# Weight staging and start-up order of the DLRM kernel: larger weight loads into overlaid buffers, four PSUM banks for the weight transposes, weight work moved behind the first chunk's gram work

A Trainium2 kernel in raw Bass, reviewed for correctness before it was run.

## The reference

~~~python
import numpy as np
import jax
import jax.numpy as jnp
def _softmax(x, axis=-1):
    return jax.nn.softmax(x, axis=axis)
def _gelu(x):
    return jax.nn.gelu(x, approximate=True)
def _silu(x):
    return jax.nn.silu(x)
def _sigmoid(x):
    return jax.nn.sigmoid(x)
def _layernorm(x, axis=-1, eps=1e-05):
    m = jnp.mean(x, axis=axis, keepdims=True)
    v = jnp.var(x, axis=axis, keepdims=True)
    return (x - m) / jnp.sqrt(v + eps)
def _scatter_add(tgt, idx, src, axis=0):
    return tgt.at[idx].add(src)
def _segment_sum(src, seg, n):
    return jax.ops.segment_sum(src, seg, n)
kernel_name = 'mk_rec_standalone_d1_rec_r8_69cc1f'
def setup_inputs(seed: int=0):
    np.random.seed(seed)
    _w = jnp.asarray
    def _rec_inputs():
        import jax
        import jax.numpy as jnp
        _rk = jax.random.key(seed)
        r_bottom_output = -0.000185639 + 0.999941 * jax.random.normal(jax.random.fold_in(_rk, 1), (2048, 27, 128), jnp.float32)
        r_bottom_mlp_output = -1.39393e-06 + 0.999914 * jax.random.normal(jax.random.fold_in(_rk, 2), (2048, 128), jnp.float32)
        return (r_bottom_output, r_bottom_mlp_output)
    r_bottom_output, r_bottom_mlp_output = _rec_inputs()
    def _L0_rec_setup():
        import jax, jax.numpy as jnp
        import numpy as np
        B, F, D = (4096, 27, 128)
        NUM_PAIRS = F * (F - 1) // 2
        NUM_INTER = D + NUM_PAIRS + 1
        MLP_SIZES = [1024, 1024, 512, 256]
        OUT_DIM = 1
        _TRIL_I, _TRIL_J = np.tril_indices(F, -1)
        def _interact(bottom_output, bottom_mlp_output):
            dots = jnp.einsum('bfd,bgd->bfg', bottom_output, bottom_output)
            pairs = dots[:, _TRIL_I, _TRIL_J]
            pad = jnp.zeros((bottom_mlp_output.shape[0], 1), bottom_mlp_output.dtype)
            return jnp.concatenate([bottom_mlp_output, pairs, pad], axis=1)
        key = jax.random.key(seed)
        ks = jax.random.split(key, 16)
        inp = {'bottom_output': jax.random.normal(ks[0], (B, F, D), jnp.float32), 'bottom_mlp_output': jax.random.normal(ks[1], (B, D), jnp.float32)}
        dims = [NUM_INTER] + MLP_SIZES
        k = 2
        for li in range(len(MLP_SIZES)):
            fan_in, fan_out = (dims[li], dims[li + 1])
            w = jax.random.normal(ks[k], (fan_out, fan_in), jnp.float32) / np.sqrt(fan_in)
            if li == 0:
                w = w.at[:, -1].set(0.0)
            inp[f'w{li}'] = w
            inp[f'b{li}'] = jnp.zeros((fan_out,), jnp.float32)
            k += 1
        inp['w_out'] = jax.random.normal(ks[k], (OUT_DIM, MLP_SIZES[-1]), jnp.float32) / np.sqrt(MLP_SIZES[-1])
        inp['b_out'] = jnp.zeros((OUT_DIM,), jnp.float32)
        return inp
    _L0_rec_all = _L0_rec_setup()
    _L0_rec_in = {k: v for k, v in _L0_rec_all.items() if k in ('w0', 'b0', 'w1', 'b1', 'w2', 'b2', 'w3', 'b3', 'w_out', 'b_out')}
    del _L0_rec_all
    return {'r_bottom_output': r_bottom_output, 'r_bottom_mlp_output': r_bottom_mlp_output, 'L0_rec_w0': _L0_rec_in['w0'], 'L0_rec_b0': _L0_rec_in['b0'], 'L0_rec_w1': _L0_rec_in['w1'], 'L0_rec_b1': _L0_rec_in['b1'], 'L0_rec_w2': _L0_rec_in['w2'], 'L0_rec_b2': _L0_rec_in['b2'], 'L0_rec_w3': _L0_rec_in['w3'], 'L0_rec_b3': _L0_rec_in['b3'], 'L0_rec_w_out': _L0_rec_in['w_out'], 'L0_rec_b_out': _L0_rec_in['b_out']}
def reference(r_bottom_output, r_bottom_mlp_output, L0_rec_w0, L0_rec_b0, L0_rec_w1, L0_rec_b1, L0_rec_w2, L0_rec_b2, L0_rec_w3, L0_rec_b3, L0_rec_w_out, L0_rec_b_out):
    import jax
    import jax.numpy as jnp
    def _L0_rec_ref(bottom_output, bottom_mlp_output, w0, b0, w1, b1, w2, b2, w3, b3, w_out, b_out):
        import jax, jax.numpy as jnp
        import numpy as np
        B, F, D = (4096, 27, 128)
        NUM_PAIRS = F * (F - 1) // 2
        NUM_INTER = D + NUM_PAIRS + 1
        MLP_SIZES = [1024, 1024, 512, 256]
        OUT_DIM = 1
        _TRIL_I, _TRIL_J = np.tril_indices(F, -1)
        def _interact(bottom_output, bottom_mlp_output):
            dots = jnp.einsum('bfd,bgd->bfg', bottom_output, bottom_output)
            pairs = dots[:, _TRIL_I, _TRIL_J]
            pad = jnp.zeros((bottom_mlp_output.shape[0], 1), bottom_mlp_output.dtype)
            return jnp.concatenate([bottom_mlp_output, pairs, pad], axis=1)
        x = _interact(bottom_output, bottom_mlp_output)
        for w, b in ((w0, b0), (w1, b1), (w2, b2), (w3, b3)):
            x = jax.nn.relu(x @ w.T + b)
        return x @ w_out.T + b_out
    y = _L0_rec_ref(r_bottom_output, r_bottom_mlp_output, L0_rec_w0, L0_rec_b0, L0_rec_w1, L0_rec_b1, L0_rec_w2, L0_rec_b2, L0_rec_w3, L0_rec_b3, L0_rec_w_out, L0_rec_b_out)
    return y
_drawn_inputs = setup_inputs
def setup_inputs(seed=0):
    import zlib
    import numpy as np
    out = dict(_drawn_inputs(seed))
    spreads = {'L0_rec_b0': (0.0, 0.8),
     'L0_rec_b1': (0.0, 0.8),
     'L0_rec_b2': (0.0, 0.761),
     'L0_rec_b3': (0.0, 0.678)}
    factors = {}
    for name, (base, spread) in spreads.items():
        noise = np.random.default_rng([zlib.crc32(name.encode()), seed]).standard_normal(out[name].shape)
        drawn = base * np.exp(spread * noise) if base else spread * noise
        out[name] = jnp.asarray(drawn.astype(out[name].dtype))
    for name, factor in factors.items():
        out[name] = (out[name] * factor).astype(out[name].dtype)
    return out
~~~

## The kernel before

This version passed the check below.

~~~python
from contextlib import ExitStack
import concourse.bass as bass
from concourse import mybir
F32 = mybir.dt.float32
F32R = mybir.dt.float32r
ALU = mybir.AluOpType
ACT = mybir.ActivationFunctionType
BATCH, FEATS, DIM = 2048, 27, 128
PAIRS = FEATS * (FEATS - 1) // 2
LAYERS = [(DIM + PAIRS + 1, 1024), (1024, 1024), (1024, 512), (512, 256)]
P = 128
CHUNK = 256
CHUNKS = BATCH // CHUNK
GROUP = 4
RUN = CHUNK // GROUP
GROUP_ROWS = GROUP * FEATS
QUAD = 32
UNIT_GROUPS = 4
UNIT_COLS = UNIT_GROUPS * GROUP_ROWS
UNITS = RUN // UNIT_GROUPS
LOAD_UNITS = 2
LOADS = UNITS // LOAD_UNITS
K_TILES = [-(-k // P) for k, _ in LAYERS]
M_TILES = [m // P for _, m in LAYERS]
TILE0 = [sum(K_TILES[j] * M_TILES[j] for j in range(n)) for n in range(5)]
K_LAST = LAYERS[0][0] - 3 * P
W0_GROUPS = TILE0[1] // 4
W_GROUPS = TILE0[4] // 4 + 1
RING = 4
RING_LOADS = 8 + 4 + 1
SLOTS = 24
OUT_SLOT, MLP_SLOT = 1, 21
FIRST_SLOT = [None, 9, 17, 22]
SPLITS = SLOTS - 1
ACC_RING, TURN_RING, GRAM_RING = 4, 2, 1
GRAM_BANKS = 2
XT_RING, XT_LAG = 4, 2
assert ACC_RING + TURN_RING + GRAM_RING * GRAM_BANKS == 8 and SLOTS % ACC_RING == 0
HOOK = 9
def slot_of(layer, m):
    if layer == 0:
        return m if m == 0 else m + 1
    return FIRST_SLOT[layer] + m
def split_of(slot):
    return slot if slot <= OUT_SLOT else slot - 1
def gather_pieces():
    out = []
    for f in range(1, FEATS):
        g = 0
        while g < f:
            p = f * (f - 1) // 2 + g
            n = min(f - g, P - p % P)
            out.append((f, g, g + n, p // P, p % P))
            g += n
    return out
PIECES = gather_pieces()
def chunk_steps(gram):
    steps, done, unit = [], 0, 0
    def hook():
        nonlocal unit
        if gram and unit < UNITS + XT_LAG:
            if unit < UNITS:
                steps.append(("turn", unit))
            if unit >= XT_LAG:
                steps.append(("gram", unit - XT_LAG))
            unit += 1
    for layer in range(4):
        if layer == 3 and gram:
            steps.append(("mlp",))
            steps.append(("pairs",))
        for m in range(M_TILES[layer]):
            k = 0
            while k < K_TILES[layer]:
                n = K_TILES[layer] - k
                if layer < 2:
                    n = min(n, (HOOK - done % HOOK) // 3)
                steps.append(("mm", layer, m, k, k + n))
                k += n
                done += 3 * n
                if layer < 2 and done % HOOK == 0:
                    hook()
            if layer == 0 and m == 0:
                steps.append(("out",))
    return steps
def dlrm_program(nc, x, x_mlp, w0, b0, w1, b1, w2, b2, w3, b3, w_out, b_out, y):
    weights = [w0, w1, w2, w3]
    biases = [b0, b1, b2, b3]
    with ExitStack() as ctx:
        def sb(name, shape, dt=F32):
            return ctx.enter_context(nc.sbuf_tensor(name, shape, dt))
        def sem(name):
            return ctx.enter_context(nc.semaphore(name))
        def shared(*specs):
            with ExitStack() as inner:
                return [inner.enter_context(nc.sbuf_tensor(n, s, F32)) for n, s in specs]
        w_hi = sb("w_hi", [P, TILE0[4] * P], F32R)
        w_lo = sb("w_lo", [P, TILE0[4] * P], F32R)
        x0 = sb("x0", [P, 4, 2, CHUNK], F32R)
        stage_w0, stage_small = shared(("stage_w0", [P, 8, LAYERS[0][0]]), ("stage_small", [P, P]))
        h_a = sb("h_a", [P, 8, 2, CHUNK], F32R)
        stage, = shared(("stage", [P, RING, 1024]))
        h_b = sb("h_b", [P, 8, 2, CHUNK], F32R)
        rows = sb("rows", [P, 2, LOAD_UNITS * UNIT_GROUPS, DIM])
        mlp_rows = sb("mlp_rows", [P, 2, P])
        xt = sb("xt", [P, XT_RING, UNIT_GROUPS, 2, GROUP * QUAD], F32R)
        parts = sb("parts", [P, 2, 2, UNIT_GROUPS, QUAD])
        low_t = sb("low_t", [P, UNIT_GROUPS, QUAD])
        grams = sb("grams", [P, FEATS, RUN])
        pairs = sb("pairs", [P, 3, CHUNK])
        ident = sb("ident", [P, P])
        h_full = sb("h_full", [P, 2, CHUNK])
        y_row = sb("y_row", [1, CHUNK])
        small_t = sb("small_t", [P, 24])
        wout_hi = sb("wout_hi", [P, 2], F32R)
        wout_lo = sb("wout_lo", [P, 2], F32R)
        bout = sb("bout", [1, 1])
        acc = ctx.enter_context(nc.psum_tensor("acc", [P, ACC_RING, 512], F32))
        turned_ps = ctx.enter_context(nc.psum_tensor("turned_ps", [P, TURN_RING, 512], F32))
        gram_ps = ctx.enter_context(nc.psum_tensor("gram_ps", [P, GRAM_RING * GRAM_BANKS, 512], F32))
        small_loaded = sem("small_loaded")
        w0_loaded = [sem(f"w0_loaded{i}") for i in range(2)]
        stage_loaded = [sem(f"stage_loaded{i}") for i in range(RING)]
        rows_loaded = [sem(f"rows_loaded{i}") for i in range(2)]
        mlp_loaded = sem("mlp_loaded")
        ident_ready = sem("ident_ready")
        pairs_zeroed = sem("pairs_zeroed")
        xt_zeroed = sem("xt_zeroed")
        parts_zeroed = sem("parts_zeroed")
        w_turned = sem("w_turned")
        w_hi_done = sem("w_hi_done")
        w_done = sem("w_done")
        turned = sem("turned")
        xt_hi_done = sem("xt_hi_done")
        xt_done = sem("xt_done")
        gram_done = sem("gram_done")
        parts_done = sem("parts_done")
        low_turned = sem("low_turned")
        sum_done = sem("sum_done")
        grams_done = sem("grams_done")
        spilled = sem("spilled")
        gathered = sem("gathered")
        pairs_hi_done = sem("pairs_hi_done")
        pairs_done = sem("pairs_done")
        filled = sem("filled")
        drained = sem("drained")
        high_done = sem("high_done")
        split_done = sem("split_done")
        y_stored = sem("y_stored")
        x_view = x.rearrange("(c n j s) f d -> c n (s f) j d", n=LOADS, j=LOAD_UNITS * UNIT_GROUPS, s=GROUP)
        mlp_view = x_mlp.rearrange("(c t p) d -> c p t d", t=2, p=P)
        y_view = y.rearrange("(c n) o -> c o n", n=CHUNK)
        blocks = nc.dram_tensor("blocks", (FEATS, FEATS, CHUNK), F32).ap()
        def missing(c, slot):
            return 1 if isinstance(c, int) and c == CHUNKS - 1 and slot > MLP_SLOT else 0
        def slot_count(c, slot):
            return c * SLOTS + slot + 2 - missing(c, slot)
        def before_in_acc(c, slot):
            return slot_count(c, slot - ACC_RING) if slot >= ACC_RING else slot_count(c - 1, slot - ACC_RING + SLOTS)
        def split_count(c, slot):
            return c * SPLITS + split_of(slot) + 2 - missing(c, slot)
        def acc_slot(slot):
            return acc[:, slot % ACC_RING, 0:CHUNK]
        def out_tile(layer, m):
            if layer == 1:
                return h_b, m
            return h_a, m + (4 if layer == 3 else 0)
        def in_tile(layer, k, part):
            kk = K_LAST if layer == 0 and k == 3 else P
            src = x0 if layer == 0 else h_b if layer == 2 else h_a
            return src[0:kk, k, part, :]
        def weight(part, layer, m, k):
            kk = K_LAST if layer == 0 and k == 3 else P
            t = TILE0[layer] + m * K_TILES[layer] + k
            return part[0:kk, t * P:(t + 1) * P]
        def out_count(c):
            return slot_count(c + 1, OUT_SLOT) - (2 if isinstance(c, int) and c == CHUNKS - 1 else 0)
        def tile_of_group(g):
            return 4 * (g if g < W0_GROUPS else g - 1)
        def cols(ap):
            return ap.rearrange("p (s i) -> p s i", s=GROUP)
        def by_sample(ap):
            return ap.rearrange("p (i s) -> p s i", s=GROUP)
        block = ctx.enter_context(nc.Block())
        @block.sync
        def _(sp):
            def load_rows(d, n):
                if isinstance(d, int) and d == 0 and n < 2:
                    pass
                else:
                    sp.wait_ge(turned, d * UNITS + (n - 1) * LOAD_UNITS)
                sp.dma_start(rows[0:GROUP_ROWS, n % 2], x_view[d, n]).then_inc(rows_loaded[n % 2], 16)
            def load_stage(n):
                if n >= RING:
                    sp.wait_ge(w_turned, W0_GROUPS + 1 + 2 * (n - RING + 1))
                if n < 12:
                    w, m = (w1, n) if n < 8 else (w2, n - 8)
                    sp.dma_start(stage[:, n % RING, :], w[m * P:(m + 1) * P, :]).then_inc(stage_loaded[n % RING], 16)
                else:
                    sp.dma_start(stage[:, n % RING, :].rearrange("p (m k) -> p m k", m=2),
                                 w3.rearrange("(m p) k -> p m k", p=P)).then_inc(stage_loaded[n % RING], 16)
            def gather(d):
                if isinstance(d, int) and d == 0:
                    sp.wait_ge(pairs_zeroed, 1)
                sp.wait_ge(grams_done, d * UNITS + UNITS)
                for s in range(GROUP):
                    sp.dma_start(blocks[:, :, s * RUN:(s + 1) * RUN],
                                 grams[QUAD * s:QUAD * s + FEATS, :, :]).then_inc(spilled, 16)
                sp.wait_ge(spilled, (d + 1) * GROUP * 16)
                for f, g0, g1, tile, p0 in PIECES:
                    sp.dma_start(pairs[p0:p0 + g1 - g0, tile], blocks[f, g0:g1]).then_inc(gathered, 16)
            def load_mlp(d):
                sp.dma_start(mlp_rows[:, :, :], mlp_view[d]).then_inc(mlp_loaded, 16)
            def store_y(c):
                sp.wait_ge(drained, out_count(c))
                sp.dma_start(y_view[c], y_row[:, :]).then_inc(y_stored, 16)
            def chunk(c):
                sp.wait_ge(filled, 1 if isinstance(c, int) and c == 0 else slot_count(c - 1, MLP_SLOT))
                load_mlp(c + 1)
                for n in range(2, LOADS):
                    load_rows(c + 1, n)
                    if n == 4 and not (isinstance(c, int) and c == 0):
                        store_y(c - 1)
                gather(c + 1)
                if not (isinstance(c, int) and c == CHUNKS - 2):
                    for n in range(2):
                        load_rows(c + 2, n)
            w0_view = w0.rearrange("(m p) k -> p m k", p=P)
            for i in range(2):
                sp.dma_start(stage_w0[:, 4 * i:4 * i + 4, :], w0_view[:, 4 * i:4 * i + 4]).then_inc(w0_loaded[i], 16)
                load_rows(0, i)
            load_mlp(0)
            r = 0
            for b, m in zip(biases + [w_out], M_TILES + [2]):
                src = b.rearrange("o (m p) -> (o m) p", p=P) if b is w_out else b.rearrange("(m p) -> m p", p=P)
                sp.dma_start(stage_small[r:r + m, :], src).then_inc(small_loaded, 16)
                r += m
            sp.dma_start(bout[:, :], b_out.rearrange("(o n) -> o n", o=1)).then_inc(small_loaded, 16)
            for n in range(RING_LOADS - 1):
                load_stage(n)
                if n + 2 < LOADS:
                    load_rows(0, n + 2)
            gather(0)
            load_stage(RING_LOADS - 1)
            for n in range(2):
                load_rows(1, n)
            chunk(0)
            with sp.Fori(1, CHUNKS - 2) as c:
                chunk(c)
            chunk(CHUNKS - 2)
            store_y(CHUNKS - 2)
            store_y(CHUNKS - 1)
            sp.wait_ge(y_stored, 16 * CHUNKS)
        @block.gpsimd
        def _(pool):
            nc.gpsimd.memset(ident[:], 0.0).then_inc(ident_ready, 1)
            pool.wait_ge(ident_ready, 1)
            nc.gpsimd.affine_select(out=ident[:], in_=ident[:], compare_op=ALU.not_equal, fill=1.0, base=0,
                                    pattern=[[-1, P]], channel_multiplier=1).then_inc(ident_ready, 1)
            nc.gpsimd.memset(pairs[:], 0.0).then_inc(pairs_zeroed, 1)
        @block.tensor
        def _(pe):
            def turn_weights(g):
                bank = g % 2
                if g >= 2:
                    pe.wait_ge(w_done, g - 1)
                if g < W0_GROUPS:
                    if g % 4 == 0:
                        pe.wait_ge(w0_loaded[g // 4], 16)
                    for k in range(4):
                        kk = K_LAST if k == 3 else P
                        last = nc.tensor.transpose(acc[0:kk, bank, k * P:(k + 1) * P],
                                                   stage_w0[:, g, k * P:k * P + kk], ident[:])
                elif g == W0_GROUPS:
                    pe.wait_ge(small_loaded, 6 * 16)
                    last = nc.tensor.transpose(acc[:, bank, 0:24], stage_small[0:24, :], ident[0:24, 0:24])
                else:
                    n, part = (g - W0_GROUPS - 1) // 2, (g - W0_GROUPS - 1) % 2
                    if part == 0:
                        pe.wait_ge(stage_loaded[n % RING], 16 * (n // RING + 1))
                    for k in range(4):
                        at = (4 * part + k) * P
                        last = nc.tensor.transpose(acc[:, bank, k * P:(k + 1) * P],
                                                   stage[:, n % RING, at:at + P], ident[:])
                last.then_inc(w_turned, 1)
            def turn(d, u):
                n = u // LOAD_UNITS
                if u % LOAD_UNITS == 0:
                    pe.wait_ge(rows_loaded[n % 2], (d * (LOADS // 2) + n // 2 + 1) * 16)
                if not (isinstance(d, int) and d == 0 and u < TURN_RING):
                    pe.wait_ge(xt_done, d * UNITS + u + 1 - TURN_RING)
                for j in range(UNIT_GROUPS):
                    last = nc.tensor.transpose(turned_ps[:, u % TURN_RING, j * GROUP_ROWS:(j + 1) * GROUP_ROWS],
                                               rows[0:GROUP_ROWS, n % 2, u % LOAD_UNITS * UNIT_GROUPS + j, :],
                                               ident[0:GROUP_ROWS, 0:GROUP_ROWS])
                last.then_inc(turned, 1)
            def gram(d, u):
                pe.wait_ge(xt_done, d * UNITS + u + 1)
                if not (isinstance(d, int) and d == 0 and u < GRAM_RING):
                    pe.wait_ge(parts_done, d * UNITS + u + 1 - GRAM_RING)
                for j in range(UNIT_GROUPS):
                    at = j % 2 * 2 * P
                    last = nc.tensor.matmul(gram_ps[:, u % GRAM_RING * GRAM_BANKS + j // 2, at:at + 2 * P], xt[:, u % XT_RING, j, 0, :],
                                            xt[:, u % XT_RING, j].rearrange("p h n -> p (h n)"), start=True, stop=True)
                last.then_inc(gram_done, 1)
            def turn_mlp(slot):
                for t in range(2):
                    last = nc.tensor.transpose(acc_slot(slot)[:, t * P:(t + 1) * P], mlp_rows[:, t, :], ident[:])
                return last
            def products(c, layer, m, k0, k1):
                slot = slot_of(layer, m)
                if k0 == 0:
                    if isinstance(c, int) and c == 0 and slot < ACC_RING - 1:
                        pe.wait_ge(w_done, W_GROUPS)
                    else:
                        pe.wait_ge(drained, before_in_acc(c, slot))
                if layer == 0 and m == 0:
                    if k0 == 0:
                        pe.wait_ge(pairs_done, c + 1)
                        pe.wait_ge(split_done, 1 if isinstance(c, int) and c == 0 else split_count(c - 1, MLP_SLOT))
                for k in range(k0, k1):
                    if layer > 0 and m == 0:
                        pe.wait_ge(split_done, split_count(c, slot_of(layer - 1, k)))
                    for n, (wp, xp) in enumerate(((w_hi, 0), (w_hi, 1), (w_lo, 0))):
                        last = nc.tensor.matmul(acc_slot(slot), weight(wp, layer, m, k), in_tile(layer, k, xp),
                                                start=(k == 0 and n == 0), stop=(k == K_TILES[layer] - 1 and n == 2))
                if k1 == K_TILES[layer]:
                    last.then_inc(filled, 2 if isinstance(c, int) and c == 0 and slot == 0 else 1)
            def out_row(c):
                pe.wait_ge(split_done, split_count(c, slot_of(3, 1)))
                pe.wait_ge(drained, before_in_acc(c + 1, OUT_SLOT))
                for k in range(2):
                    for n, (wp, xp) in enumerate(((wout_hi, 0), (wout_hi, 1), (wout_lo, 0))):
                        last = nc.tensor.matmul(acc_slot(OUT_SLOT)[0:1], wp[:, k:k + 1], h_a[:, 4 + k, xp, :],
                                                start=(k == 0 and n == 0), stop=(k == 1 and n == 2))
                last.then_inc(filled, 1)
            def chunk(c):
                ends = isinstance(c, int) and c == CHUNKS - 1
                for step in chunk_steps(not ends):
                    if step[0] == "mm":
                        products(c, *step[1:])
                    elif step[0] == "turn":
                        turn(c + 1, step[1])
                    elif step[0] == "gram":
                        gram(c + 1, step[1])
                    elif step[0] == "out" and not (isinstance(c, int) and c == 0):
                        out_row(c - 1)
                    elif step[0] == "mlp":
                        pe.wait_ge(mlp_loaded, (c + 2) * 16)
                        pe.wait_ge(drained, before_in_acc(c, MLP_SLOT))
                        turn_mlp(MLP_SLOT).then_inc(filled, 1)
            pe.wait_ge(ident_ready, 2)
            for g in range(W0_GROUPS + 1):
                turn_weights(g)
            for u in range(UNITS + XT_LAG):
                if u < UNITS:
                    turn(0, u)
                    turn_weights(W0_GROUPS + 1 + u)
                if u >= XT_LAG:
                    gram(0, u - XT_LAG)
            for g in range(W0_GROUPS + 1 + UNITS, W_GROUPS):
                turn_weights(g)
            pe.wait_ge(w_done, W_GROUPS)
            pe.wait_ge(mlp_loaded, 16)
            turn_mlp(SLOTS - 1).then_inc(filled, 1)
            chunk(0)
            with pe.Fori(1, CHUNKS - 1) as c:
                chunk(c)
            chunk(CHUNKS - 1)
            out_row(CHUNKS - 1)
        @block.scalar
        def _(act):
            def weights_hi(g):
                act.wait_ge(w_turned, g + 1)
                t = tile_of_group(g)
                if g == W0_GROUPS:
                    nc.scalar.activation(small_t[:], acc[:, g % 2, 0:24], ACT.Copy)
                    last = nc.scalar.activation(wout_hi[:], acc[:, g % 2, 22:24], ACT.Copy)
                elif g < W0_GROUPS:
                    nc.scalar.activation(w_hi[:, t * P:(t + 3) * P], acc[:, g % 2, 0:3 * P], ACT.Copy)
                    last = nc.scalar.activation(w_hi[0:K_LAST, (t + 3) * P:(t + 4) * P],
                                                acc[0:K_LAST, g % 2, 3 * P:4 * P], ACT.Copy)
                else:
                    last = nc.scalar.activation(w_hi[:, t * P:(t + 4) * P], acc[:, g % 2, :], ACT.Copy)
                last.then_inc(w_hi_done, 1)
            def turned_hi(d, u):
                act.wait_ge(turned, d * UNITS + u + 1)
                if isinstance(d, int) and d == 0 and u < XT_RING:
                    act.wait_ge(xt_zeroed, 1)
                else:
                    act.wait_ge(gram_done, d * UNITS + u + 1 - XT_RING)
                nc.scalar.activation(
                    xt[:, u % XT_RING, :, 0, :].rearrange("p j (s f) -> p j s f", s=GROUP)[:, :, :, 0:FEATS],
                    turned_ps[:, u % TURN_RING, 0:UNIT_COLS].rearrange("p (j s f) -> p j s f", s=GROUP, f=FEATS),
                    ACT.Copy).then_inc(xt_hi_done, 1)
            def gram_parts(d, u):
                act.wait_ge(gram_done, d * UNITS + u + 1)
                if not (isinstance(d, int) and d == 0 and u < 2):
                    act.wait_ge(grams_done, d * UNITS + u - 1)
                else:
                    act.wait_ge(parts_zeroed, 1)
                b = u % GRAM_RING * GRAM_BANKS
                for s in range(GROUP):
                    quad = slice(QUAD * s, QUAD * s + FEATS)
                    last = nc.scalar.activation(
                        parts[quad, u % 2, :, :, 0:FEATS],
                        gram_ps[quad, b:b + GRAM_BANKS, :].rearrange("p a (b h n) -> p h (a b) n", h=2, n=P)[
                            :, :, :, QUAD * s:QUAD * s + FEATS], ACT.Copy)
                last.then_inc(parts_done, 1)
            def drain(c, slot, full, src, func, **kw):
                act.wait_ge(filled, slot_count(c, slot))
                if slot == 2 or slot > 3:
                    act.wait_ge(split_done, split_count(c, slot - 2))
                elif slot == 3 and isinstance(c, int) and c == 0:
                    act.wait_ge(split_done, 1)
                elif not (isinstance(c, int) and c == 0):
                    act.wait_ge(split_done, split_count(c - 1, SLOTS - 2 if slot == 0 else SLOTS - 1))
                nc.scalar.activation(full, src, func, **kw).then_inc(
                    drained, 2 if isinstance(c, int) and c == 0 and slot == 0 else 1)
            def pairs_hi(d):
                act.wait_ge(gathered, (d + 1) * 16 * len(PIECES))
                nc.scalar.activation(x0[:, 1:4, 0, :], pairs[:], ACT.Copy).then_inc(pairs_hi_done, 1)
            def out_row(c):
                act.wait_ge(filled, out_count(c))
                if not (isinstance(c, int) and c == 0):
                    act.wait_ge(y_stored, c * 16)
                nc.scalar.activation(by_sample(y_row[:, :]), cols(acc_slot(OUT_SLOT)[0:1]), ACT.Identity,
                                     bias=bout[:, :]).then_inc(drained, 1)
            def chunk(c):
                ends = isinstance(c, int) and c == CHUNKS - 1
                for step in chunk_steps(not ends):
                    if step[0] == "mm":
                        _, layer, m, _, k1 = step
                        if k1 == K_TILES[layer]:
                            bias = small_t[:, sum(M_TILES[:layer]) + m:sum(M_TILES[:layer]) + m + 1]
                            slot = slot_of(layer, m)
                            drain(c, slot, h_full[:, slot % 2, :], acc_slot(slot), ACT.Relu, bias=bias)
                    elif step[0] == "turn":
                        turned_hi(c + 1, step[1])
                    elif step[0] == "gram":
                        gram_parts(c + 1, step[1])
                    elif step[0] == "mlp":
                        drain(c, MLP_SLOT, cols(h_full[:, MLP_SLOT % 2, :]), by_sample(acc_slot(MLP_SLOT)), ACT.Copy)
                    elif step[0] == "pairs":
                        pairs_hi(c + 1)
                    elif step[0] == "out" and not (isinstance(c, int) and c == 0):
                        out_row(c - 1)
            for g in range(W0_GROUPS + 1):
                weights_hi(g)
            for u in range(UNITS + XT_LAG):
                if u < UNITS:
                    turned_hi(0, u)
                    weights_hi(W0_GROUPS + 1 + u)
                if u >= XT_LAG:
                    gram_parts(0, u - XT_LAG)
            for g in range(W0_GROUPS + 1 + UNITS, W_GROUPS):
                weights_hi(g)
            act.wait_ge(filled, 1)
            nc.scalar.activation(cols(h_full[:, 1, :]), by_sample(acc_slot(SLOTS - 1)), ACT.Copy).then_inc(drained, 1)
            pairs_hi(0)
            chunk(0)
            with act.Fori(1, CHUNKS - 1) as c:
                chunk(c)
            chunk(CHUNKS - 1)
            out_row(CHUNKS - 1)
        @block.vector
        def _(dve):
            def weights_lo(g):
                dve.wait_ge(w_hi_done, g + 1)
                t = tile_of_group(g)
                if g == W0_GROUPS:
                    last = nc.vector.tensor_tensor(wout_lo[:], acc[:, g % 2, 22:24], wout_hi[:].bitcast(F32), ALU.subtract)
                elif g < W0_GROUPS:
                    a, b = t * P, (t + 3) * P
                    nc.vector.tensor_tensor(w_lo[:, a:b], acc[:, g % 2, 0:3 * P], w_hi[:, a:b].bitcast(F32), ALU.subtract)
                    a, b = b, b + P
                    last = nc.vector.tensor_tensor(w_lo[0:K_LAST, a:b], acc[0:K_LAST, g % 2, 3 * P:4 * P],
                                                   w_hi[0:K_LAST, a:b].bitcast(F32), ALU.subtract)
                else:
                    a, b = t * P, (t + 4) * P
                    last = nc.vector.tensor_tensor(w_lo[:, a:b], acc[:, g % 2, :], w_hi[:, a:b].bitcast(F32), ALU.subtract)
                last.then_inc(w_done, 1)
            def turned_lo(d, u):
                dve.wait_ge(xt_hi_done, d * UNITS + u + 1)
                hi, lo = (xt[:, u % XT_RING, :, h, :].rearrange("p j (s f) -> p j s f", s=GROUP)[:, :, :, 0:FEATS]
                          for h in range(2))
                nc.vector.tensor_tensor(
                    lo, turned_ps[:, u % TURN_RING, 0:UNIT_COLS].rearrange("p (j s f) -> p j s f", s=GROUP, f=FEATS),
                    hi.bitcast(F32), ALU.subtract).then_inc(xt_done, 1)
            def gram_sum(d, u):
                n = d * UNITS + u + 1
                hh, hl = parts[:, u % 2, 0], parts[:, u % 2, 1]
                dve.wait_ge(parts_done, n)
                if not (isinstance(d, int) and d == 0 and u == 0):
                    dve.wait_ge(grams_done, n - 1)
                nc.vector.transpose(low_t[:, :, :].rearrange("p j g -> p (j g)"),
                                    hl.rearrange("p j g -> p (j g)")).then_inc(low_turned, 1)
                nc.vector.tensor_tensor(hh, hh, hl, ALU.add).then_inc(sum_done, 1)
                dve.wait_ge(low_turned, n)
                dve.wait_ge(sum_done, n)
                if not (isinstance(d, int) and d == 0) and u == 0:
                    dve.wait_ge(spilled, d * GROUP * 16)
                nc.vector.tensor_tensor(
                    grams[:, :, u * UNIT_GROUPS:(u + 1) * UNIT_GROUPS].rearrange("p g j -> p j g"),
                    hh[:, :, 0:FEATS], low_t[:, :, 0:FEATS], ALU.add).then_inc(grams_done, 1)
            def split(full, high, low, n):
                nc.vector.tensor_copy(high, full).then_inc(high_done, 1)
                dve.wait_ge(high_done, n)
                nc.vector.tensor_tensor(low, full, high.bitcast(F32), ALU.subtract).then_inc(split_done, 1)
            def split_slot(c, slot, h, t):
                dve.wait_ge(drained, slot_count(c, slot))
                split(h_full[:, slot % 2, :], h[:, t, 0, :], h[:, t, 1, :], split_count(c, slot))
            def pairs_lo(d):
                dve.wait_ge(pairs_hi_done, d + 1)
                nc.vector.tensor_tensor(x0[:, 1:4, 1, :], pairs[:], x0[:, 1:4, 0, :].bitcast(F32),
                                        ALU.subtract).then_inc(pairs_done, 1)
            def chunk(c):
                ends = isinstance(c, int) and c == CHUNKS - 1
                for step in chunk_steps(not ends):
                    if step[0] == "mm":
                        _, layer, m, _, k1 = step
                        if k1 == K_TILES[layer]:
                            split_slot(c, slot_of(layer, m), *out_tile(layer, m))
                    elif step[0] == "turn":
                        turned_lo(c + 1, step[1])
                    elif step[0] == "gram":
                        gram_sum(c + 1, step[1])
                    elif step[0] == "mlp":
                        split_slot(c, MLP_SLOT, x0, 0)
                    elif step[0] == "pairs":
                        pairs_lo(c + 1)
            nc.vector.memset(xt[:].bitcast(F32), 0.0).then_inc(xt_zeroed, 1)
            nc.vector.memset(parts[:], 0.0).then_inc(parts_zeroed, 1)
            for g in range(W0_GROUPS + 1):
                weights_lo(g)
            for u in range(UNITS + XT_LAG):
                if u < UNITS:
                    turned_lo(0, u)
                    weights_lo(W0_GROUPS + 1 + u)
                if u >= XT_LAG:
                    gram_sum(0, u - XT_LAG)
            for g in range(W0_GROUPS + 1 + UNITS, W_GROUPS):
                weights_lo(g)
            dve.wait_ge(drained, 1)
            split(h_full[:, 1, :], x0[:, 0, 0, :], x0[:, 0, 1, :], 1)
            pairs_lo(0)
            chunk(0)
            with dve.Fori(1, CHUNKS - 1) as c:
                chunk(c)
            chunk(CHUNKS - 1)
_INS = ['r_bottom_output', 'r_bottom_mlp_output', 'L0_rec_w0', 'L0_rec_b0', 'L0_rec_w1', 'L0_rec_b1', 'L0_rec_w2',
        'L0_rec_b2', 'L0_rec_w3', 'L0_rec_b3', 'L0_rec_w_out', 'L0_rec_b_out']
_OUTS = [((2048, 1), 'float32')]
def kernel(**inputs):
    import numpy as _np
    import concourse.bacc as _bacc
    from concourse import mybir as _mybir
    from concourse.bass_utils import run_bass_kernel_spmd as _run
    nc = _bacc.Bacc("TRN2", target_bir_lowering=False, num_devices=1, dynamic_dma_scratch_size=2048)
    arrays, args = {}, []
    for name in _INS:
        a = _np.ascontiguousarray(inputs[name])
        arrays[f"in_{name}_dram"] = a
        args.append(nc.dram_tensor(f"in_{name}_dram", a.shape, _mybir.dt.from_np(a.dtype), kind="ExternalInput").ap())
    for i, (shape, dtype) in enumerate(_OUTS):
        dt = _mybir.dt.from_np(_np.dtype(dtype))
        args.append(nc.dram_tensor(f"out_{i}_dram", shape, dt, kind="ExternalOutput").ap())
    dlrm_program(nc, *args)
    r = _run(nc, [arrays], core_ids=[0])
    return r.results[0]["out_0_dram"]
~~~

## The change

The change shortens the start-up by replacing the four-slot ring of row-block loads with a few large weight DMAs. `stage_w0` and then `stage_a` occupy the space that later becomes `h_a`, `stage_b` occupies the space of `h_b`, and `stage_w3` and `stage_small` get space of their own. The first chunk's feature rows load first, so the transposes and gram products start at once, with the first-layer weight groups slipped in from unit `W0_UNIT` on. The weight transposes now rotate through all four `acc` banks, so the tensor engine runs further ahead of the hi/lo split.

~~~diff
--- before.py
+++ after.py
@@ -25,17 +25,16 @@
 TILE0 = [sum(K_TILES[j] * M_TILES[j] for j in range(n)) for n in range(5)]
 K_LAST = LAYERS[0][0] - 3 * P
 W0_GROUPS = TILE0[1] // 4
 W_GROUPS = TILE0[4] // 4 + 1
-RING = 4
-RING_LOADS = 8 + 4 + 1
 SLOTS = 24
 OUT_SLOT, MLP_SLOT = 1, 21
 FIRST_SLOT = [None, 9, 17, 22]
 SPLITS = SLOTS - 1
 ACC_RING, TURN_RING, GRAM_RING = 4, 2, 1
 GRAM_BANKS = 2
 XT_RING, XT_LAG = 4, 2
+W0_UNIT = 4
 assert ACC_RING + TURN_RING + GRAM_RING * GRAM_BANKS == 8 and SLOTS % ACC_RING == 0
 HOOK = 9
 def slot_of(layer, m):
     if layer == 0:
@@ -95,12 +94,15 @@
                 return [inner.enter_context(nc.sbuf_tensor(n, s, F32)) for n, s in specs]
         w_hi = sb("w_hi", [P, TILE0[4] * P], F32R)
         w_lo = sb("w_lo", [P, TILE0[4] * P], F32R)
         x0 = sb("x0", [P, 4, 2, CHUNK], F32R)
-        stage_w0, stage_small = shared(("stage_w0", [P, 8, LAYERS[0][0]]), ("stage_small", [P, P]))
+        stage_w0, = shared(("stage_w0", [P, 8, LAYERS[0][0]]))
+        stage_a, = shared(("stage_a", [P, 4, 1024]))
         h_a = sb("h_a", [P, 8, 2, CHUNK], F32R)
-        stage, = shared(("stage", [P, RING, 1024]))
+        stage_b, = shared(("stage_b", [P, 4, 1024]))
         h_b = sb("h_b", [P, 8, 2, CHUNK], F32R)
+        stage_w3 = sb("stage_w3", [P, 2, 512])
+        stage_small = sb("stage_small", [24, P])
         rows = sb("rows", [P, 2, LOAD_UNITS * UNIT_GROUPS, DIM])
         mlp_rows = sb("mlp_rows", [P, 2, P])
         xt = sb("xt", [P, XT_RING, UNIT_GROUPS, 2, GROUP * QUAD], F32R)
         parts = sb("parts", [P, 2, 2, UNIT_GROUPS, QUAD])
@@ -118,9 +120,12 @@
         turned_ps = ctx.enter_context(nc.psum_tensor("turned_ps", [P, TURN_RING, 512], F32))
         gram_ps = ctx.enter_context(nc.psum_tensor("gram_ps", [P, GRAM_RING * GRAM_BANKS, 512], F32))
         small_loaded = sem("small_loaded")
         w0_loaded = [sem(f"w0_loaded{i}") for i in range(2)]
-        stage_loaded = [sem(f"stage_loaded{i}") for i in range(RING)]
+        w1_head_loaded = sem("w1_head_loaded")
+        w1_tail_loaded = sem("w1_tail_loaded")
+        w2_loaded = sem("w2_loaded")
+        w3_loaded = sem("w3_loaded")
         rows_loaded = [sem(f"rows_loaded{i}") for i in range(2)]
         mlp_loaded = sem("mlp_loaded")
         ident_ready = sem("ident_ready")
         pairs_zeroed = sem("pairs_zeroed")
@@ -188,17 +193,10 @@
                     pass
                 else:
                     sp.wait_ge(turned, d * UNITS + (n - 1) * LOAD_UNITS)
                 sp.dma_start(rows[0:GROUP_ROWS, n % 2], x_view[d, n]).then_inc(rows_loaded[n % 2], 16)
-            def load_stage(n):
-                if n >= RING:
-                    sp.wait_ge(w_turned, W0_GROUPS + 1 + 2 * (n - RING + 1))
-                if n < 12:
-                    w, m = (w1, n) if n < 8 else (w2, n - 8)
-                    sp.dma_start(stage[:, n % RING, :], w[m * P:(m + 1) * P, :]).then_inc(stage_loaded[n % RING], 16)
-                else:
-                    sp.dma_start(stage[:, n % RING, :].rearrange("p (m k) -> p m k", m=2),
-                                 w3.rearrange("(m p) k -> p m k", p=P)).then_inc(stage_loaded[n % RING], 16)
+            def load_weights(dst, w, m0, m1, loaded):
+                sp.dma_start(dst, w.rearrange("(m p) k -> p m k", p=P)[:, m0:m1]).then_inc(loaded, 16)
             def gather(d):
                 if isinstance(d, int) and d == 0:
                     sp.wait_ge(pairs_zeroed, 1)
                 sp.wait_ge(grams_done, d * UNITS + UNITS)
@@ -223,25 +221,33 @@
                 gather(c + 1)
                 if not (isinstance(c, int) and c == CHUNKS - 2):
                     for n in range(2):
                         load_rows(c + 2, n)
-            w0_view = w0.rearrange("(m p) k -> p m k", p=P)
+            load_rows(0, 0)
+            load_rows(0, 1)
             for i in range(2):
-                sp.dma_start(stage_w0[:, 4 * i:4 * i + 4, :], w0_view[:, 4 * i:4 * i + 4]).then_inc(w0_loaded[i], 16)
-                load_rows(0, i)
+                load_weights(stage_w0[:, 4 * i:4 * i + 4, :], w0, 4 * i, 4 * i + 4, w0_loaded[i])
+                load_rows(0, 2 + i)
+            load_rows(0, 4)
             load_mlp(0)
+            load_weights(stage_b[:, :, :], w1, 0, 4, w1_head_loaded)
+            load_rows(0, 5)
+            load_weights(stage_w3[:, :, :], w3, 0, 2, w3_loaded)
+            load_rows(0, 6)
+            load_rows(0, 7)
             r = 0
             for b, m in zip(biases + [w_out], M_TILES + [2]):
                 src = b.rearrange("o (m p) -> (o m) p", p=P) if b is w_out else b.rearrange("(m p) -> m p", p=P)
                 sp.dma_start(stage_small[r:r + m, :], src).then_inc(small_loaded, 16)
                 r += m
             sp.dma_start(bout[:, :], b_out.rearrange("(o n) -> o n", o=1)).then_inc(small_loaded, 16)
-            for n in range(RING_LOADS - 1):
-                load_stage(n)
-                if n + 2 < LOADS:
-                    load_rows(0, n + 2)
+            sp.wait_ge(w_turned, W0_GROUPS)
+            load_weights(stage_a[:, :, :], w1, 4, 8, w1_tail_loaded)
+            def load_w2():
+                sp.wait_ge(w_turned, W0_GROUPS + 1 + 8)
+                load_weights(stage_b[:, :, :], w2, 0, 4, w2_loaded)
             gather(0)
-            load_stage(RING_LOADS - 1)
+            load_w2()
             for n in range(2):
                 load_rows(1, n)
             chunk(0)
             with sp.Fori(1, CHUNKS - 2) as c:
@@ -259,11 +265,11 @@
             nc.gpsimd.memset(pairs[:], 0.0).then_inc(pairs_zeroed, 1)
         @block.tensor
         def _(pe):
             def turn_weights(g):
-                bank = g % 2
-                if g >= 2:
-                    pe.wait_ge(w_done, g - 1)
+                bank = g % ACC_RING
+                if g >= ACC_RING:
+                    pe.wait_ge(w_done, g + 1 - ACC_RING)
                 if g < W0_GROUPS:
                     if g % 4 == 0:
                         pe.wait_ge(w0_loaded[g // 4], 16)
                     for k in range(4):
@@ -274,14 +280,16 @@
                     pe.wait_ge(small_loaded, 6 * 16)
                     last = nc.tensor.transpose(acc[:, bank, 0:24], stage_small[0:24, :], ident[0:24, 0:24])
                 else:
                     n, part = (g - W0_GROUPS - 1) // 2, (g - W0_GROUPS - 1) % 2
-                    if part == 0:
-                        pe.wait_ge(stage_loaded[n % RING], 16 * (n // RING + 1))
+                    src, loaded = [(stage_b[:, n % 4], w1_head_loaded), (stage_a[:, n % 4], w1_tail_loaded),
+                                   (stage_b[:, n % 4], w2_loaded),
+                                   (stage_w3.rearrange("p m k -> p (m k)"), w3_loaded)][n // 4]
+                    if n % 4 == 0 and part == 0:
+                        pe.wait_ge(loaded, 16)
                     for k in range(4):
                         at = (4 * part + k) * P
-                        last = nc.tensor.transpose(acc[:, bank, k * P:(k + 1) * P],
-                                                   stage[:, n % RING, at:at + P], ident[:])
+                        last = nc.tensor.transpose(acc[:, bank, k * P:(k + 1) * P], src[:, at:at + P], ident[:])
                 last.then_inc(w_turned, 1)
             def turn(d, u):
                 n = u // LOAD_UNITS
                 if u % LOAD_UNITS == 0:
@@ -348,17 +356,16 @@
                         pe.wait_ge(mlp_loaded, (c + 2) * 16)
                         pe.wait_ge(drained, before_in_acc(c, MLP_SLOT))
                         turn_mlp(MLP_SLOT).then_inc(filled, 1)
             pe.wait_ge(ident_ready, 2)
-            for g in range(W0_GROUPS + 1):
-                turn_weights(g)
             for u in range(UNITS + XT_LAG):
                 if u < UNITS:
                     turn(0, u)
-                    turn_weights(W0_GROUPS + 1 + u)
                 if u >= XT_LAG:
                     gram(0, u - XT_LAG)
-            for g in range(W0_GROUPS + 1 + UNITS, W_GROUPS):
+                if 0 <= u - W0_UNIT < W0_GROUPS:
+                    turn_weights(u - W0_UNIT)
+            for g in range(W0_GROUPS, W_GROUPS):
                 turn_weights(g)
             pe.wait_ge(w_done, W_GROUPS)
             pe.wait_ge(mlp_loaded, 16)
             turn_mlp(SLOTS - 1).then_inc(filled, 1)
@@ -372,16 +379,16 @@
             def weights_hi(g):
                 act.wait_ge(w_turned, g + 1)
                 t = tile_of_group(g)
                 if g == W0_GROUPS:
-                    nc.scalar.activation(small_t[:], acc[:, g % 2, 0:24], ACT.Copy)
-                    last = nc.scalar.activation(wout_hi[:], acc[:, g % 2, 22:24], ACT.Copy)
+                    nc.scalar.activation(small_t[:], acc[:, g % ACC_RING, 0:24], ACT.Copy)
+                    last = nc.scalar.activation(wout_hi[:], acc[:, g % ACC_RING, 22:24], ACT.Copy)
                 elif g < W0_GROUPS:
-                    nc.scalar.activation(w_hi[:, t * P:(t + 3) * P], acc[:, g % 2, 0:3 * P], ACT.Copy)
+                    nc.scalar.activation(w_hi[:, t * P:(t + 3) * P], acc[:, g % ACC_RING, 0:3 * P], ACT.Copy)
                     last = nc.scalar.activation(w_hi[0:K_LAST, (t + 3) * P:(t + 4) * P],
-                                                acc[0:K_LAST, g % 2, 3 * P:4 * P], ACT.Copy)
+                                                acc[0:K_LAST, g % ACC_RING, 3 * P:4 * P], ACT.Copy)
                 else:
-                    last = nc.scalar.activation(w_hi[:, t * P:(t + 4) * P], acc[:, g % 2, :], ACT.Copy)
+                    last = nc.scalar.activation(w_hi[:, t * P:(t + 4) * P], acc[:, g % ACC_RING, :], ACT.Copy)
                 last.then_inc(w_hi_done, 1)
             def turned_hi(d, u):
                 act.wait_ge(turned, d * UNITS + u + 1)
                 if isinstance(d, int) and d == 0 and u < XT_RING:
@@ -443,17 +450,16 @@
                     elif step[0] == "pairs":
                         pairs_hi(c + 1)
                     elif step[0] == "out" and not (isinstance(c, int) and c == 0):
                         out_row(c - 1)
-            for g in range(W0_GROUPS + 1):
-                weights_hi(g)
             for u in range(UNITS + XT_LAG):
                 if u < UNITS:
                     turned_hi(0, u)
-                    weights_hi(W0_GROUPS + 1 + u)
                 if u >= XT_LAG:
                     gram_parts(0, u - XT_LAG)
-            for g in range(W0_GROUPS + 1 + UNITS, W_GROUPS):
+                if 0 <= u - W0_UNIT < W0_GROUPS:
+                    weights_hi(u - W0_UNIT)
+            for g in range(W0_GROUPS, W_GROUPS):
                 weights_hi(g)
             act.wait_ge(filled, 1)
             nc.scalar.activation(cols(h_full[:, 1, :]), by_sample(acc_slot(SLOTS - 1)), ACT.Copy).then_inc(drained, 1)
             pairs_hi(0)
@@ -467,18 +473,18 @@
             def weights_lo(g):
                 dve.wait_ge(w_hi_done, g + 1)
                 t = tile_of_group(g)
                 if g == W0_GROUPS:
-                    last = nc.vector.tensor_tensor(wout_lo[:], acc[:, g % 2, 22:24], wout_hi[:].bitcast(F32), ALU.subtract)
+                    last = nc.vector.tensor_tensor(wout_lo[:], acc[:, g % ACC_RING, 22:24], wout_hi[:].bitcast(F32), ALU.subtract)
                 elif g < W0_GROUPS:
                     a, b = t * P, (t + 3) * P
-                    nc.vector.tensor_tensor(w_lo[:, a:b], acc[:, g % 2, 0:3 * P], w_hi[:, a:b].bitcast(F32), ALU.subtract)
+                    nc.vector.tensor_tensor(w_lo[:, a:b], acc[:, g % ACC_RING, 0:3 * P], w_hi[:, a:b].bitcast(F32), ALU.subtract)
                     a, b = b, b + P
-                    last = nc.vector.tensor_tensor(w_lo[0:K_LAST, a:b], acc[0:K_LAST, g % 2, 3 * P:4 * P],
+                    last = nc.vector.tensor_tensor(w_lo[0:K_LAST, a:b], acc[0:K_LAST, g % ACC_RING, 3 * P:4 * P],
                                                    w_hi[0:K_LAST, a:b].bitcast(F32), ALU.subtract)
                 else:
                     a, b = t * P, (t + 4) * P
-                    last = nc.vector.tensor_tensor(w_lo[:, a:b], acc[:, g % 2, :], w_hi[:, a:b].bitcast(F32), ALU.subtract)
+                    last = nc.vector.tensor_tensor(w_lo[:, a:b], acc[:, g % ACC_RING, :], w_hi[:, a:b].bitcast(F32), ALU.subtract)
                 last.then_inc(w_done, 1)
             def turned_lo(d, u):
                 dve.wait_ge(xt_hi_done, d * UNITS + u + 1)
                 hi, lo = (xt[:, u % XT_RING, :, h, :].rearrange("p j (s f) -> p j s f", s=GROUP)[:, :, :, 0:FEATS]
@@ -529,17 +535,16 @@
                     elif step[0] == "pairs":
                         pairs_lo(c + 1)
             nc.vector.memset(xt[:].bitcast(F32), 0.0).then_inc(xt_zeroed, 1)
             nc.vector.memset(parts[:], 0.0).then_inc(parts_zeroed, 1)
-            for g in range(W0_GROUPS + 1):
-                weights_lo(g)
             for u in range(UNITS + XT_LAG):
                 if u < UNITS:
                     turned_lo(0, u)
-                    weights_lo(W0_GROUPS + 1 + u)
                 if u >= XT_LAG:
                     gram_sum(0, u - XT_LAG)
-            for g in range(W0_GROUPS + 1 + UNITS, W_GROUPS):
+                if 0 <= u - W0_UNIT < W0_GROUPS:
+                    weights_lo(u - W0_UNIT)
+            for g in range(W0_GROUPS, W_GROUPS):
                 weights_lo(g)
             dve.wait_ge(drained, 1)
             split(h_full[:, 1, :], x0[:, 0, 0, :], x0[:, 0, 1, :], 1)
             pairs_lo(0)
~~~

## The check

The check is the build for the chip, then a run in the instruction-level simulator with its race detector on. The run must end, and the outputs must be finite and agree with the reference within bounds. The ways it can end:

A. it passes
B. a data race: two accesses to the same memory (SBUF, PSUM or DRAM) that nothing orders, a PSUM bank conflict among them
C. a semaphore race: a wait that different increments can meet, or an increment or clear that is not ordered with a wait and can change what the wait sees
D. deadlock or hang: instructions wait on each other for ever, whether the build finds the cycle, the simulator stops, or the run times out
E. NaN or inf turns up in an output or on the way
F. wrong values: finite, but they differ from the reference by more than the check allows
G. a read of memory that was never written or still holds another tile's data, or an access out of bounds
H. the build refuses the kernel: no space, an operand or instruction that the hardware rules do not allow, or a check of the builder such as low-precision accumulation
I. the chip stops the program with an error

## The review, before the run

**Overlaid staging (highest risk).** `stage_w0`, `stage_a` and `h_a` share one address.
- The `stage_a` load is issued after `sp.wait_ge(w_turned, W0_GROUPS)`, a wait for 8. Groups 0..7 are exactly the `stage_w0` readers and are counted first. They themselves waited on both `w0_loaded` semaphores, so read-then-write and write-then-write are both ordered.
- `stage_b` takes w1 blocks 0..3, read by groups 9..16. `load_w2` waits for `W0_GROUPS + 1 + 8` = 17, which is groups 0..16. That is exact.
- DVE first writes `h_a` and `h_b` in `chunk(0)`, after `weights_lo` for all 35 groups. Each of those waits on `w_hi_done`, which follows `w_turned`, so every transpose out of staging is finished.

**PSUM `acc` ring.** Group g writes bank g % 4 and waits for `w_done` ≥ g − 3, which means group g − 4 has finished its DVE read. DVE follows ACT through `w_hi_done`, so no bank has two users at once. The ACT and DVE indices all became `g % ACC_RING`. The hand-over to the chunks still waits for `W_GROUPS` = 35 before `turn_mlp(SLOTS - 1)` writes bank 3. Slot 3 still waits for `drained` ≥ 1.

**Deadlock.** PE, ACT and DVE all run unit u, gram u − 2, weight group u − 4 in the same order.
- Group 0 runs at u = 4 and group 7 at u = 11, inside the 18 iterations.
- SP issues `w0_loaded[0]` before its wait for `turned` ≥ 2, and `w0_loaded[1]` before its wait for 4.
- Row loads 2..7 wait for `turned` ≥ 2, 4, 6, 8, 10, 12. Each count is reached with rows already loaded.
- All eight row loads precede SP's wait on `w_turned`. `gather(0)` needs 16 grams, and those depend on no weight beyond w0.
- PE stops at group 17 for `w1_tail_loaded`, issued before the gather. It stops at group 25 for `w2_loaded`, whose load is queued on SP behind the gather and beyond that needs only group 16. No cycle appears.

**Semaphore values.** Each new load semaphore gets one DMA and one wait for 16. `small_loaded` still collects 6 × 16. `w_turned` has PE as its only source.

**Weight layout.** n = 0..3 reads `stage_b`, 4..7 `stage_a`, 8..11 `stage_b` again, 12 `stage_w3`.
- Group 9 maps to tile 32, group 25 to tile 96, and groups 33 and 34 to tiles 128 and 132. These match `TILE0` = 0, 32, 96, 128.
- In `stage_w3` the flattened column (4·part + k)·128 selects row block m = part. That is right for four K tiles.

**Uninitialised reads.** Every staging column that is read is written by its load. The 96-row last w0 tile is still cut with `K_LAST`. The 24 rows of `stage_small` are filled by 8 + 8 + 4 + 2 + 2.

**Numerics.** The hi/lo split and all products are unchanged.

**SBUF space.** Per partition:
- `w_hi` and `w_lo` 139264, `x0` 8192, `h_a` and `h_b` 32768
- `rows` 8192, `mlp_rows` 1024, `xt` 16384, `parts` 2048, `low_t` 512
- `grams` 6912, `pairs` 3072, `ident` 512, `h_full` 2048, `y_row` 1024

The small tensors add about 192 with padding, which gives 222144 before the change. `stage_w3` adds 4096 and `stage_small` 512, for 226752. The Trainium skill's SBUF page gives 224 KiB per partition, 229376 bytes. Less the 2048 of `dynamic_dma_scratch_size`, that is 227328. About 576 bytes remain, so it fits, but narrowly.

**Least trust.** The build is the least certain part. One concern is the thin space margin. The other is `stage_w3.rearrange(...)`, called on the tensor itself where the rest of the kernel indexes an on-chip tensor first. A tensor is expected to accept it.

Chances: A 83%, B 4%, C 1%, D 2%, E 1%, F 1%, G 1%, H 6%, I 1%.

Forecast: A

## The result

The version passed the check.

## Why

The check passed, so the race detector found no unordered accesses in that run and the space sufficed. No run with a part left out is shown, so the reasons below come from the code.

**`stage_w0` under `stage_a`, both under `h_a`.** The three share one address: 15360, 16384 and 16384 bytes per partition. The `stage_a` load follows `sp.wait_ge(w_turned, W0_GROUPS)`. The tensor engine alone raises `w_turned`, in group order, so 8 means groups 0 to 7, the only readers of `stage_w0`, are finished.
- That count leaves out group 8, which reads `stage_small`. The change moved `stage_small` to its own space. At its old place, bytes 15360 to 15871 of the overlay, the tail load could have overwritten the biases before group 8 turned them (not run).

**`stage_b` used twice.** It holds w1 blocks 0 to 3 for groups 9 to 16, then w2. `sp.wait_ge(w_turned, W0_GROUPS + 1 + 8)` waits for 17, which includes group 16. A wait for 16 would have let the w2 load run against group 16's transposes, which read the second half of block 3 (not run).

**Staging against `h_a` and `h_b`.** The vector engine first writes these in `chunk(0)`. Before that it has run `weights_lo` for all 35 groups, each behind `w_hi_done`, which is behind `w_turned`. Each staging load was awaited by the tensor engine before its first transpose.

**Four banks of `acc`.** Group g writes bank g % 4 after `pe.wait_ge(w_done, g + 1 - ACC_RING)`. The value g − 3 says that group g − 4 is finished on the vector engine, and so on the scalar engine too.
- All three engines index `g % ACC_RING`. A reader left at `g % 2` would have read group 2 out of bank 0 (not run).
- The later `pe.wait_ge(w_done, W_GROUPS)` protects bank 3 before `turn_mlp(SLOTS - 1)`.

**Progress.** The three compute engines interleave alike: unit u, gram u − 2, weight group u − 4. Groups 0 to 7 fall at u = 4 to 11, inside the 18 trips.
- Row load n, for n from 2 to 7, waits for `turned` ≥ 2(n − 1), which units fed by earlier loads supply.
- All eight row loads precede the wait for `w_turned` ≥ 8. Had that wait stood before `load_rows(0, 5)`, the tensor engine would have stopped at u = 10 for those rows with `w_turned` at 6, and SP would have waited for 8 for ever (not run).
- `gather(0)` needs 16 grams, all finished on trips that precede group 8. The w1 tail is issued before the gather. Group 25 is the first to need w2, and the w2 load, queued on SP behind the gather, waits beyond that only for group 16.

**Layout.** Group 9 + 2n + part lands on tile 32 + 8n + 4·part. For w1 this is row block n and for w2 row block n − 8, each with eight K tiles. For w3, groups 33 and 34 land on 128 and 132, one row block each.

**Space.** The listed tensors come to 226752 bytes per partition against 227328, if `dynamic_dma_scratch_size=2048` is the whole reserve. The build accepted the kernel, so the total fits; the exact margin is not shown.

The evidence does not settle whether start-up became shorter, since no timing is shown. The size of the error against the bounds is not shown either.

## On a chip

The Trainium skill's PSUM page says that two engines on one bank and quadrant at the same time raise an error and corrupt data on the chip; by the code, the `w_turned`, `w_hi_done` and `w_done` chain keeps each `acc` bank to one engine at a time during start-up. Nothing shown covers a run on a chip, so the start-up time that the change aims at and the chip's own rounding of the float32r products remain open.

## The review in hindsight

The forecast was right. The deciding step was to match each reuse wait to the exact groups it covers: "Groups 0..7 are exactly the `stage_w0` readers and are counted first" and "= 17, which is groups 0..16. That is exact." With the progress count over units, this closed the race and deadlock suspicions.

There are two small gaps. The review counts the cost of the separate `stage_small` but does not say why it had to leave the overlay: the wait for 8 does not cover group 8, so the move is part of what keeps the tail load safe.

The space sum takes `dynamic_dma_scratch_size` as a per-partition reserve without support. The old version's own total, 222144, already exceeds the roughly 208 KiB left by a 16 KiB reserve, and that version passed. This would have supported a smaller reserve before any run.

"A tensor is expected to accept it", about `stage_w3.rearrange(...)`, was likewise an assumption, and it was marked as one; the pass settles it.

## What to carry to other kernels

When a ring of staging slots becomes a few large loads over shared addresses, list for each overlay the last reader of the old contents and check that the wait value counts that reader and that nothing else lives in the same bytes.
When the number of rotating PSUM banks changes, check the producer's wait distance and every consumer's bank index together.
When start-up work is reordered, walk the issuing queue's waits against the compute order with numbers, because one wait placed before a load that feeds its own condition stops everything.
